# A change to a kernel

A Trainium2 kernel in raw Bass for eight cores. Each change is traced through the code before it is run; then its result is given, and at the end why.

## The inputs

From the reference program:

~~~python
kernel_name = 'mk_seq_preln_d1_jaxref_2048_768c83'
~~~

The reference program's inputs, by name, type and shape, before any split over the cores:

~~~text
L0_attn_hidden_states: float32 [4, 2048, 2048]
L0_attn_Wq_down: float32 [512, 2048]
L0_attn_bq_down: float32 [512]
L0_attn_Wkv_down: float32 [512, 2048]
L0_attn_bkv_down: float32 [512]
L0_attn_Wq_up: float32 [1024, 512]
L0_attn_bq_up: float32 [1024]
L0_attn_Wk_up: float32 [1024, 512]
L0_attn_bk_up: float32 [1024]
L0_attn_Wv_up: float32 [2048, 512]
L0_attn_bv_up: float32 [2048]
L0_attn_Wo: float32 [2048, 2048]
L0_attn_bo: float32 [2048]
L0_ffn_rms_weight: float32 [2048]
L0_ffn_router_w: float32 [2048, 8]
L0_ffn_w_gate: float32 [8, 2048, 1024]
L0_ffn_w_up: float32 [8, 2048, 1024]
L0_ffn_w_down: float32 [8, 1024, 2048]
L0_ffn_sw_gate: float32 [2048, 1024]
L0_ffn_sw_up: float32 [2048, 1024]
L0_ffn_sw_down: float32 [1024, 2048]
~~~

## The kernel

This version passes the check below. Parts that the changes do not touch are left out, as marked.

~~~python
import math
from contextlib import ExitStack
import numpy as np
import concourse.bass as bass
import concourse.mybir as mybir
from concourse.bass_utils import run_bass_kernel_spmd
F32 = mybir.dt.float32
BF16 = mybir.dt.bfloat16
U32 = mybir.dt.uint32
AF = mybir.ActivationFunctionType
ALU = mybir.AluOpType
AX = mybir.AxisListType
P = 128
H = 2048
LAT = 512
QHW = 1024
S = 2048
NTOK = 1024
NE = 8
NB = 31
NR = 23
SKIP = 65536.0
FF = 1024
MAGIC = 1.5 * 2 ** 23
EPS_LN = 1e-5
EPS_RMS = 1e-6
INV2PI = float(np.float32(1.0 / (2 * math.pi)))
TWOPI = float(np.float32(2 * math.pi))
SCL = 1.0 / math.sqrt(128.0)
LNB = math.log(10000.0) / 256.0
SBUF = [
    ("W2", [128, 8192], BF16, 17024),
    ("W1", [128, 8192], BF16, 33408),
    ("W3", [128, 4096], BF16, 189056),
    ("W4", [128, 4096], BF16, 197248),
    ("W5", [128, 8192], BF16, 123520),
    ("x_in", [128, 2048], F32, [49792, 57984, 66176]),
    ("x_ln", [128, 2048], BF16, [74368, 78464, 82560, 86656]),
    ("xT", [128, 8192], BF16, [90752, 107136]),
    ("kv_latT", [128, 2048], BF16, [139904, 144000, 148096, 152192]),
    ("q_latT", [128, 1024], BF16, [205440, 207488, 209536, 211584]),
    ("ck", [128, 2048], F32, [156288, 164480]),
    ("sk", [128, 2048], F32, [172672, 180864]),
    ("ttmp", [128, 2048], F32, 213632),
    ("th", [128, 192], F32, 221824),
    ("sn", [128, 192], F32, 222592),
    ("cs", [128, 192], F32, 223360),
    ("pos96", [128, 96], F32, 224128),
    ("K", [128, 2048], BF16, [17024, 21120, 25216, 29312, 33408, 37504, 41600, 45696, 66176, 70272, 74368, 78464, 82560, 86656, 90752, 94848]),
    ("q", [128, 1024], BF16, [49792, 51840, 53888, 55936, 57984, 60032, 62080, 64128, 98944, 100992, 103040, 105088, 107136, 109184, 111232, 113280]),
    ("ra", [128, 2048], F32, [115328, 213632]),
    ("sq", [128, 512], BF16, [221824, 222848, 223872, 224896]),
    ("V", [128, 8256], BF16, [189056, 205568]),
    ("bv_bc", [128, 512], F32, 222080),
    ("A_T", [128, 1024], BF16, [115328, 117376, 119424, 121472]),
    ("AO", [128, 16384], BF16, 156288),
    ("WoT", [128, 32768], BF16, 17024),
    ("x_ot", [128, 2048], F32, [189056, 197248]),
    ("bo_bc", [128, 2048], F32, 205440),
    ("h", [128, 2048], BF16, [213632, 217728]),
    ("hn", [128, 1024], F32, 221824),
    ("w_bc", [128, 2048], F32, 115328),
    ("hT", [128, 2048], BF16, [156288, 160384, 164480, 168576, 172672, 176768, 180864, 184960]),
    ("gu", [128, 4096], BF16, [123520, 131712, 139904, 148096, 82560, 90752, 98944, 107136]),
    ("dw", [128, 4096], BF16, [17024, 25216, 33408, 41600]),
    ("eo", [128, 2048], F32, [49792, 57984]),
    ("hg", [128, 2048], BF16, [66176, 70272]),
    ("hTr", [128, 2048], BF16, 74368),
    ("t1", [128, 512], F32, [78464, 80512]),
    ("a_tm", [128, 512], BF16, [221824, 222848]),
    ("aT", [128, 512], BF16, [223872, 224896]),
    ("tri", [128, 128], BF16, 205440),
    ("onesq", [128, 128], BF16, 205696),
    ("mx", [128, 8], F32, 205952),
    ("lgs", [128, 64], F32, 205984),
    ("pe", [128, 64], F32, 206240),
    ("rk", [128, 64], F32, 206496),
    ("rg", [128, 64], F32, 206752),
    ("maskf", [128, 64], F32, 207008),
    ("maskb", [128, 64], BF16, 207264),
    ("cmb", [128, 72], BF16, 207392),
    ("cw", [128, 64], F32, 207552),
    ("rkn", [128, 72], F32, 207808),
    ("nb", [128, 8], F32, 208096),
    ("cum", [128, 8], F32, 208128),
    ("sA", [128, 8], F32, 208160),
    ("sB", [128, 8], F32, 208192),
    ("slotA", [128, 8], U32, 208224),
    ("slotB", [128, 8], U32, 208256),
    ("srcA", [128, 16], F32, 208288),
    ("srcB", [128, 16], F32, 208352),
    ("iob", [128, 23], F32, 208416),
    ("io8", [128, 8], F32, 208512),
    ("eb", [128, 23], F32, 208544),
    ("skp", [128, 23], F32, 208640),
    ("eg", [128, 23], F32, 208736),
    ("ixg", [128, 184], U32, 208928),
    ("tabsb", [128, 46], F32, 210048),
    ("wsl", [128, 23], F32, 210240),
    ("tki", [128, 23], U32, 210336),
    ("ident_bf", [128, 128], BF16, 225920),
    ("ones_f32", [128, 128], F32, 226432),
    ("router_sb", [128, 128], BF16, 226944),
    ("selk", [128, 96], BF16, 227200),
    ("sel16", [128, 16], F32, 227392),
    ("bsel", [128, 16], F32, 227456),
    ("bqd", [128, 4], F32, 227520),
    ("bkvd", [128, 4], F32, 227552),
    ("bqup", [128, 8], F32, 227584),
    ("bkup", [128, 8], F32, 227616),
    ("stats6", [128, 24], F32, [227648, 227744]),
    ("mv", [128, 32], F32, 227840),
    ("ln_x", [128, 16], F32, 227968),
    ("rs_x", [128, 16], F32, 228032),
    ("nb_x", [128, 16], F32, 228096),
    ("nmx", [128, 8], F32, 228160),
    ("nm2", [128, 2], F32, 228192),
    ("ebias", [128, 16], F32, 228224),
    ("ifr", [128, 2], F32, 228288),
    ("c_pi2", [128, 1], F32, 228320),
    ("c_eps5", [128, 1], F32, 228352),
    ("r2", [128, 2], F32, [228416, 228448]),
    ("lg", [128, 64], F32, 228480),
    ("c_epsr", [128, 1], F32, 229280),
    ("sc_e", [128, 1], F32, 228832),
    ("sc_f", [128, 1], F32, 228864),
]
SEMS = """g_id g_const g_ident s_ifr v_tab v_ang s_sin g_tb g_tab
v_st v_mv s_ln s_r v_b s_xln t_tr v_tr s_tr t_lat s_lat
t_kq s_kq v_rp g_rp t_nu v_nr v_bd s_bnd v_bsel t_bnd v_ebias
t_v v_v t_s s_exp t_pv v_r2 v_ev
t_w v_w t_op v_op v_bn v_agg s_l2 s_r2 v_f2 g_xb s_hn v_wm t_h s_hs t_rt v_lg
v_nm s_pe g_tri v_rg v_mask t_rk v_rk v_slot v_tok
t_wf t_aT t_hT s_si s_hT s_eo v_a v_aT v_eo""".split()
LOADS = """bqd bkvd bqup bkup bv rmsw pos selk sel16 router w1 w2 w3 w4 w5 wo bo zo zh tab sc rb
x0 x1 x2 xo0 xo1 xs0 xs1 hs0 hs1
gu0 gu1 gu2 gu3 gu4 gu5 gu6 gu7 dw0 dw1 dw2 dw3 hg0 hg1 eo0 eo1""".split()
class Count:
    def __init__(self, h):
        self.h = h
        self.n = 0
    def up(self):
        self.n += 1
        return self.n
class Space:
    pass
def declare(nc, st):
    k = Space()
    d = {}
    def dram(name, shape, dt=F32, kind="ExternalInput"):
        d[name] = nc.dram_tensor(name, list(shape), dt, kind=kind)
    dram("x_perm", [S, H]); dram("pos96", [P, 96]); dram("selk", [P, 96]); dram("sel16", [12, 16])
    dram("wqdT", [H, LAT]); dram("wkvdT", [H, LAT])
    dram("wqupT", [LAT, QHW]); dram("wkupT", [LAT, QHW]); dram("wvupT", [LAT, H])
    dram("woT", [H, H])
    dram("bqd", [P, 4]); dram("bkvd", [P, 4]); dram("bqup", [P, 8]); dram("bkup", [P, 8])
    dram("bv", [1, H]); dram("bo", [1, H])
    dram("rmsw", [1, H]); dram("router", [H, NE])
    dram("rgu", [NE * 1024, 4096]); dram("rdn", [NE * 512, 4096])
    dram("sgu", [1024, 4096]); dram("sdn", [512, 4096])
    dram("zpad", [P, H]); dram("tab0", [NR * P, 2], U32)
    dram("out", [NTOK + P, H], F32, "ExternalOutput")
    dram("hd", [NTOK + P, H], BF16, "Internal"); dram("tab", [NR * P, 2], U32, "Internal")
    k.d = d
    t = {}
    for name, shape, dt, off in SBUF:
        if isinstance(off, list):
            t[name] = [nc.alloc_sbuf_tensor_at(f"{name}{i}", shape, dt, offset=o) for i, o in enumerate(off)]
        else:
            t[name] = nc.alloc_sbuf_tensor_at(name, shape, dt, offset=off)
    k.t = t
    k.PS0 = st.enter_context(nc.psum_tensor("PS0", [P, 2048], F32))
    k.PS1 = st.enter_context(nc.psum_tensor("PS1", [P, 2048], F32))
    k.PS0b = k.PS0.bitcast(BF16)
    k.PS1b = k.PS1.bitcast(BF16)
    k.bank = [k.PS0[:, b * 512:(b + 1) * 512] for b in range(4)] + [k.PS1[:, b * 512:(b + 1) * 512] for b in range(4)]
    k.s = {n: st.enter_context(nc.semaphore(n)) for n in SEMS}
    k.ld = {n: st.enter_context(nc.semaphore("d_" + n)) for n in LOADS}
    return k
def tensor_program(e, k):
    s, ld, t = k.s, k.ld, k.t
    PS0, PS1, PS0b, PS1b = k.PS0, k.PS1, k.PS0b, k.PS1b
    bank = k.bank
    e.wait_ge(s["g_ident"], 1)
    n_lat = 0
    def latent(g, m, W):
        nonlocal n_lat
        b = bank[n_lat % 4]
        if n_lat >= 4:
            e.wait_ge(s["s_lat"], n_lat - 3)
        for kk in range(16):
            mm = e.matmul(b[:, :], W[:, kk * LAT + m * P: kk * LAT + (m + 1) * P],
                          t["xT"][g % 2][:, kk * 512:(kk + 1) * 512], start=(kk == 0), stop=(kk == 15))
        mm.then_inc(s["t_lat"], 1)
        n_lat += 1
    for i in range(20):
        if i < 16:
            e.wait_ge(s["s_xln"], i + 1)
            if i >= 2:
                e.wait_ge(s["v_tr"], i - 1)
                e.wait_ge(s["s_tr"], i - 1)
            for wave in range(2):
                c0 = (i % 2) * 2048 + wave * 1024
                for kk in range(8):
                    c = wave * 8 + kk
                    tr = e.transpose(PS1b[:, c0 + kk * P: c0 + (kk + 1) * P],
                                     t["x_ln"][i % 4][:, c * P:(c + 1) * P], t["ident_bf"][:, :])
                tr.then_inc(s["t_tr"], 1)
        if i >= 4:
            g, m = (i - 4) // 4, i % 4
            if m == 0:
                e.wait_ge(s["v_tr"], 4 * g + 4)
                e.wait_ge(s["s_tr"], 4 * g + 4)
            if g == 0 and m == 0:
                e.wait_ge(ld["w2"], 16)
            latent(g, m, t["W2"])
            if g < 2:
                if g == 0 and m == 0:
                    e.wait_ge(ld["w1"], 16)
                latent(g, m, t["W1"])
    e.wait_ge(ld["w4"], 16)
    e.wait_ge(ld["w3"], 16)
    e.wait_ge(ld["selk"], 16)
    def norms(u):
        ct, j = divmod(u, 4)
        e.wait_ge(s["s_kq"], u + 1)
        if j == 0 and ct >= 2:
            e.wait_ge(s["v_nr"], ct - 1)
        nb = bank[6 + ct % 2]
        e.matmul(nb[0:12, :], t["selk"][:, j * 12:(j + 1) * 12], t["sq"][2 * (u % 2)][:, :],
                 start=(j == 0), stop=False)
        e.matmul(nb[0:12, :], t["selk"][:, (j + 4) * 12:(j + 5) * 12], t["sq"][2 * (u % 2) + 1][:, :],
                 start=False, stop=(j == 3)).then_inc(s["t_nu"], 1)
    for u in range(24):
        ct, j = divmod(u, 4)
        if ct < 4:
            W, lat, c0 = t["W4"], t["kv_latT"], ct * 512
        else:
            W, lat, c0 = t["W3"], t["q_latT"], (ct - 4) * 512
        if u == 0:
            e.wait_ge(s["s_lat"], 24)
        if u >= 3:
            e.wait_ge(s["v_rp"], u - 2)
        for which in range(2):
            jj = j + 4 * which
            for kk in range(4):
                mm = e.matmul(bank[2 * (u % 3) + which][:, :], W[:, kk * QHW + jj * P: kk * QHW + (jj + 1) * P],
                              lat[kk][:, c0:c0 + 512], start=(kk == 0), stop=(kk == 3))
# ... lines 249 to 253 left out
    def values(n):
        grp, tc = divmod(n, 16)
        b = bank[4 + n % 4] if n < 16 else bank[7]
        if n == 0:
            e.wait_ge(ld["w5"], 16)
            e.wait_ge(s["v_rp"], 24)
            e.wait_ge(s["s_kq"], 24)
            e.wait_ge(s["v_nr"], 6)
        if n >= 4:
            e.wait_ge(s["v_v"], n - 3 if n < 16 else n)
        for kk in range(4):
            mm = e.matmul(b[:, :], t["kv_latT"][kk][:, tc * P:(tc + 1) * P],
                          t["W5"][:, kk * H + grp * 512: kk * H + (grp + 1) * 512], start=(kk == 0), stop=(kk == 3))
        mm.then_inc(s["t_v"], 1)
    def scores(g):
        R, jp = divmod(g, 8)
        h, qt = divmod(R, 2)
        if g >= 2:
            e.wait_ge(s["s_exp"], g - 1)
        for kc in (2 * jp, 2 * jp + 1):
            mm = e.matmul(bank[2 * (g % 2) + kc % 2][:, :], t["K"][h][:, kc * P:(kc + 1) * P],
                          t["q"][h][:, qt * 512:(qt + 1) * 512], start=True, stop=True)
        mm.then_inc(s["t_s"], 1)
    def weigh(g):
# ... lines 278 to 282 left out
        for pair in range(2):
# ... lines 284 to 286 left out
            for kc in (2 * jp, 2 * jp + 1):
                for qc in (2 * pair, 2 * pair + 1):
                    o = (qc % 2) * 129
                    a0 = (kc % 2) * 512 + qc * P
                    mm = e.matmul(b[:, o:o + 129], t["A_T"][g % 4][:, a0:a0 + P],
                                  t["V"][(h // 4) % 2][:, (h % 4) * 2064 + kc * 129:(h % 4) * 2064 + (kc + 1) * 129],
                                  start=(kc == 0 and qc % 2 == 0), stop=(kc == 15),
                                  skip_group_check=True)
        mm.then_inc(s["t_pv"], 1)
    for n in range(16):
        values(n)
# ... lines 298 to 309 left out
    def rows_t(j):
        for wave in range(2):
            for kk in range(8):
                c = wave * 8 + kk
                tr = e.transpose(PS1b[:, wave * 1024 + kk * P: wave * 1024 + (kk + 1) * P],
                                 t["AO"][:, j * H + c * P: j * H + (c + 1) * P], t["ident_bf"][:, :])
            tr.then_inc(s["t_w"], 1)
    def h_t(i):
        if i >= 1:
            e.wait_ge(s["v_lg"], i)
        e.wait_ge(s["v_wm"], 2 * i + 2)
        for wave in range(2):
            for kk in range(8):
                c = wave * 8 + kk
                tr = e.transpose(PS1b[:, 2048 + wave * 1024 + kk * P: 2048 + wave * 1024 + (kk + 1) * P],
                                 t["h"][i % 2][:, c * P:(c + 1) * P], t["ident_bf"][:, :])
            tr.then_inc(s["t_h"], 1)
    def logits(i):
        e.wait_ge(s["s_hs"], 2 * i + 2)
        for kk in range(16):
            mm = e.matmul(PS1[:, 1024:1032], t["hT"][i][:, kk * P:(kk + 1) * P],
                          t["router_sb"][:, kk * 8:(kk + 1) * 8], start=(kk == 0), stop=(kk == 15))
        mm.then_inc(s["t_rt"], 1)
    e.wait_ge(s["v_ev"], 64)
    rows_t(0)
    e.wait_ge(ld["wo"], 32)
    e.wait_ge(ld["router"], 16)
    for j in range(8):
        for nsl in range(4):
# ... lines 339 to 367 left out
    for i in range(NB):
        r = i - 8
        nth = 16 if i < 8 else 16 * (i - 6)
        tok = t["hT"][i] if i < 8 else t["hTr"]
        if i == 2:
            e.wait_ge(s["v_rk"], 1)
        for half in range(2):
# ... lines 375 to 380 left out
            for kk in range(16):
# ... lines 382 to 386 left out
                if kk % 4 == 0:
                    e.wait_ge(ld[f"gu{c}"], nth)
                W = t["gu"][c]
                w0 = (kk % 4) * 1024
# ... lines 391 to 398 left out
        if i == 1:
            e.wait_ge(s["v_mask"], 1)
            e.wait_ge(s["g_tri"], 1)
            e.matmul(PS0[:, 512:576], t["tri"][:, :], t["maskb"][:, :], start=True, stop=False)
            e.matmul(PS0[:, 512:576], t["onesq"][:, :], t["cmb"][:, 0:64], start=False, stop=True)
            e.matmul(PS0[:, 576:584], t["onesq"][:, :], t["cmb"][:, 64:72],
                     start=True, stop=True).then_inc(s["t_rk"], 1)
# ... lines 406 to 424 left out
def vector_program(e, k):
    s, ld, t = k.s, k.ld, k.t
    PS0, PS1, PS0b, PS1b = k.PS0, k.PS1, k.PS0b, k.PS1b
    bank = k.bank
    def small_angles():
        tab = Count(s["v_tab"])
        th, sn, cs = t["th"], t["sn"], t["cs"]
        e.wait_ge(ld["pos"], 16)
        e.wait_ge(s["s_ifr"], 1)
        for c in range(2):
            e.tensor_scalar(th[:, c * 96:(c + 1) * 96], t["pos96"][:, :], t["ifr"][:, c:c + 1], None,
                            ALU.mult).then_inc(tab.h, 1)
            tab.up()
        e.wait_ge(tab.h, tab.n)
        e.tensor_scalar(sn[:, :], th[:, :], INV2PI, None, ALU.mult).then_inc(tab.h, 1)
        tab.up()
        e.tensor_scalar(cs[:, :], th[:, :], INV2PI, 0.25, ALU.mult, ALU.add).then_inc(tab.h, 1)
        e.wait_ge(tab.h, tab.up())
        e.tensor_scalar(sn[:, :], sn[:, :], MAGIC, -MAGIC, ALU.add, ALU.add).then_inc(tab.h, 1)
        tab.up()
        e.tensor_scalar(cs[:, :], cs[:, :], MAGIC, -MAGIC, ALU.add, ALU.add).then_inc(tab.h, 1)
        e.wait_ge(tab.h, tab.up())
        e.scalar_tensor_tensor(sn[:, :], sn[:, :], -TWOPI, th[:, :], ALU.mult, ALU.add).then_inc(tab.h, 1)
        tab.up()
        e.scalar_tensor_tensor(cs[:, :], cs[:, :], -TWOPI, th[:, :], ALU.mult, ALU.add).then_inc(tab.h, 1)
        e.wait_ge(tab.h, tab.up())
        e.tensor_scalar(sn[:, :], sn[:, :], 3.141591, -3.141591, ALU.min, ALU.max).then_inc(tab.h, 1)
        tab.up()
        e.tensor_scalar(cs[:, :], cs[:, :], 1.570795, -4.712387, ALU.min, ALU.max).then_inc(tab.h, 1)
        e.wait_ge(tab.h, tab.up())
        e.engine_nop().then_inc(s["v_ang"], 1)
    st = Count(s["v_st"])
    def stats(i):
        buf = t["x_in"][i % 3]
        e.wait_ge(ld[f"x{i % 3}"], 16 * (i // 3 + 1))
        for gi in range(4):
            e.bn_stats(t["stats6"][i % 2][:, gi * 6:(gi + 1) * 6],
                       buf[:, gi * 512:(gi + 1) * 512]).then_inc(st.h, 1)
            st.up()
        e.wait_ge(st.h, st.n)
        e.bn_aggr(t["mv"][:, 2 * i:2 * i + 2],
                  t["stats6"][i % 2][:, :].rearrange("p (g x) -> p g x", x=3)).then_inc(s["v_mv"], 1)
        e.wait_ge(s["v_mv"], i + 1)
    def shift(i):
        e.wait_ge(s["s_r"], i + 1)
        e.scalar_tensor_tensor(t["nb_x"][:, i:i + 1], t["mv"][:, 2 * i:2 * i + 1], -1.0, t["rs_x"][:, i:i + 1],
                               ALU.mult, ALU.mult).then_inc(s["v_b"], 1)
    def half_tr(i):
        e.wait_ge(s["t_tr"], 2 * i + 1)
        g, tc = divmod(i, 4)
        if g >= 2 and tc == 0:
            e.wait_ge(s["t_lat"], 8 if g == 2 else 16)
        e.tensor_copy(t["xT"][g % 2][:, 0:4096].rearrange("p (k c) -> p k c", c=512)[:, :, tc * P:(tc + 1) * P],
                      PS1b[:, (i % 2) * 2048:(i % 2) * 2048 + 1024].rearrange("p (k c) -> p k c", c=P)
                      ).then_inc(s["v_tr"], 1)
# ... lines 480 to 488 left out
    for u in range(24):
        ct, j = divmod(u, 4)
        bias_t = t["bkup"] if ct < 4 else t["bqup"]
        c0 = (ct if ct < 4 else ct - 4) * 512
        ck, sk = t["ck"][j % 2][:, c0:c0 + 512], t["sk"][j % 2][:, c0:c0 + 512]
        A, B = bank[2 * (u % 3)], bank[2 * (u % 3) + 1]
        ra = t["ra"][u % 2]
        if u == 0:
            e.wait_ge(s["g_tab"], 4)
            e.wait_ge(ld["bkup"], 16)
            e.wait_ge(ld["bqup"], 16)
        if u >= 2:
            e.wait_ge(s["g_rp"], u - 1)
# ... lines 502 to 522 left out
    e.wait_ge(s["s_bnd"], 2)
    e.wait_ge(ld["sel16"], 16)
    e.tensor_scalar(t["bsel"][0:12, :], t["sel16"][0:12, :], t["nm2"][0:12, 0:1], -1.01 * SCL,
                    ALU.mult, ALU.mult).then_inc(s["v_bsel"], 1)
    for b in range(2):
# ... lines 528 to 531 left out
    def values(n):
        grp, tc = divmod(n, 16)
        b = bank[4 + n % 4] if n < 16 else bank[7]
        if tc == 0:
            e.wait_ge(ld["bv"], 16 * (grp + 1))
        e.wait_ge(s["t_v"], n + 1)
        e.tensor_tensor(t["V"][grp % 2][:, :].rearrange("p (h x) -> p h x", x=2064)[:, :, tc * 129: tc * 129 + 128],
                        b[:, :].rearrange("p (h x) -> p h x", x=P),
                        t["bv_bc"][:, :].rearrange("p (h x) -> p h x", x=P), ALU.add).then_inc(s["v_v"], 1)
# ... lines 541 to 544 left out
    def settle(R):
        h, qt = divmod(R, 2)
        e.wait_ge(s["t_pv"], 8 * R + 8)
        for pair in range(2):
            b = bank[4 + (2 * R + pair) % 3][:, 0:258].rearrange("p (c x) -> p c x", x=129)
            r2 = t["r2"][pair]
            e.reciprocal(r2[:, :], b[:, :, 128]).then_inc(s["v_r2"], 1)
            e.wait_ge(s["v_r2"], 2 * R + pair + 1)
            a0 = (qt * 4 + 2 * pair) * H
            e.tensor_tensor(t["AO"][:, a0:a0 + 2 * H].rearrange("p (c x) -> p c x", x=H)[:, :, h * P:(h + 1) * P],
                            b[:, :, 0:128], r2[:, :].unsqueeze(2).to_broadcast([P, 2, P]),
                            ALU.mult).then_inc(s["v_ev"], 1)
# ... lines 557 to 563 left out
    def rows_t(j):
        for wave in range(2):
            e.wait_ge(s["t_w"], 2 * j + wave + 1)
            if wave == 0:
                e.wait_ge(s["t_w"], 2 * j + 2)
            e.tensor_copy(t["AO"][:, j * H + wave * 1024: j * H + (wave + 1) * 1024],
                          PS1b[:, wave * 1024:(wave + 1) * 1024]).then_inc(s["v_w"], 1)
    def logits(i):
        e.wait_ge(s["t_rt"], i + 1)
        e.tensor_copy(t["lg"][:, i * 8:(i + 1) * 8], PS1[:, 1024:1032]).then_inc(s["v_lg"], 1)
    rows_t(0)
    bn = Count(s["v_bn"])
    for j in range(8):
# ... lines 577 to 594 left out
        for hf in range(2):
            h0 = hf * 1024
            e.wait_ge(s["s_hn"], 2 * j + hf + 1)
            if hf == 0 and j == 0:
                e.wait_ge(ld["rmsw"], 16)
            if hf == 0 and j >= 2:
                e.wait_ge(s["t_h"], 2 * j - 2)
# ... lines 602 to 606 left out
    def tiles(name):
        return t[name][:, 0:64].rearrange("p (t e) -> p t e", e=8)
    def over_e(name):
        return t[name][:, :].unsqueeze(2).to_broadcast([P, 8, 8])
    def over_t(name):
        return t[name][:, :].unsqueeze(1).to_broadcast([P, 8, 8])
    def less_max():
        e.wait_ge(s["v_lg"], 8)
        e.tensor_reduce(t["mx"][:, :], tiles("lg"), AX.X, ALU.max).then_inc(rg.h, 1)
        e.wait_ge(rg.h, rg.up())
        e.tensor_tensor(tiles("lgs"), tiles("lg"), over_e("mx"), ALU.subtract).then_inc(s["v_nm"], 1)
    def choose():
# ... lines 619 to 621 left out
        for d in range(1, 8):
# ... lines 623 to 627 left out
            e.wait_ge(rg.h, rg.up())
        e.tensor_scalar(t["maskf"][:, :], t["rk"][:, :], 2.0, None, ALU.is_lt).then_inc(rg.h, 1)
        rg.up()
        e.tensor_scalar(t["maskb"][:, :], t["rk"][:, :], 2.0, None, ALU.is_lt).then_inc(rg.h, 1)
        rg.up()
        e.memset(t["cmb"][:, 0:8], 0.0).then_inc(rg.h, 1)
# ... lines 634 to 646 left out
    def place():
# ... lines 648 to 660 left out
        e.wait_ge(rg.h, rg.up())
        e.tensor_scalar(t["nb"][:, :], t["nb"][:, :], 128.0, None, ALU.mult).then_inc(rg.h, 1)
        e.wait_ge(rg.h, rg.up())
        e.tensor_tensor(tiles("rk"), tiles("rkn"), over_t("nb"), ALU.add).then_inc(rg.h, 1)
# ... lines 665 to 690 left out
        rg.up()
        e.tensor_scalar(t["eb"][:, :], t["iob"][:, :], t["cum"][:, 0:1], None, ALU.is_ge).then_inc(rg.h, 1)
        e.wait_ge(rg.h, rg.up())
        for x in range(1, 8):
            e.scalar_tensor_tensor(t["eb"][:, :], t["iob"][:, :], t["cum"][:, x:x + 1], t["eb"][:, :],
                                   ALU.is_ge, ALU.add).then_inc(rg.h, 1)
            e.wait_ge(rg.h, rg.up())
        e.tensor_scalar(t["eb"][:, :], t["eb"][:, :], 7.0, None, ALU.min).then_inc(rg.h, 1)
        e.wait_ge(rg.h, rg.up())
        e.memset(t["skp"][:, 0:1], 0.0).then_inc(rg.h, 1)
        rg.up()
        e.tensor_tensor(t["skp"][:, 1:NR], t["eb"][:, 1:NR], t["eb"][:, 0:NR - 1], ALU.is_equal).then_inc(rg.h, 1)
        e.wait_ge(rg.h, rg.up())
        e.tensor_scalar(t["skp"][:, :], t["skp"][:, :], SKIP, None, ALU.mult).then_inc(rg.h, 1)
        e.wait_ge(rg.h, rg.up())
        e.scalar_tensor_tensor(t["eg"][:, :], t["eb"][:, :], 128.0, t["skp"][:, :], ALU.mult, ALU.add).then_inc(rg.h, 1)
# ... lines 707 to 712 left out
    for i in range(NB):
# ... lines 714 to 729 left out
        if i < 8:
            e.tensor_copy(t["eo"][i % 2][:, 1024:2048], PS1[:, 1024:2048]).then_inc(s["v_eo"], 1)
        else:
            e.tensor_scalar(t["eo"][i % 2][:, 1024:2048], PS1[:, 1024:2048], t["wsl"][:, i - 8:i - 7], None,
                            ALU.mult).then_inc(s["v_eo"], 1)
        if i == 0:
# ... lines 736 to 739 left out
        if i == 5:
            e.wait_ge(ld["rb"], 16)
            tab = t["tabsb"][:, :].rearrange("p (b x) -> p b x", x=2)
            e.tensor_copy(t["wsl"][:, :], tab[:, :, 1]).then_inc(rg.h, 1)
            e.wait_ge(rg.h, rg.up())
            e.tensor_copy(t["tki"][:, :], t["tabsb"].bitcast(U32)[:, :].rearrange("p (b x) -> p b x", x=2)[:, :, 0]).then_inc(s["v_tok"], 1)
def scalar_program(e, k):
    s, ld, t = k.s, k.ld, k.t
# ... lines 748 to 752 left out
    def latents(g, m):
        nonlocal n_lat
        for side in range(2 if g < 2 else 1):
            e.wait_ge(s["t_lat"], n_lat + 1)
            bias_t, out = (t["bkvd"], t["kv_latT"]) if side == 0 else (t["bqd"], t["q_latT"])
            e.activation(out[m][:, g * 512:(g + 1) * 512], bank[n_lat % 4][:, :], AF.Identity,
                         bias=bias_t[:, m:m + 1]).then_inc(s["s_lat"], 1)
            n_lat += 1
    def half_tr(i):
        e.wait_ge(s["t_tr"], 2 * i + 2)
        g, tc = divmod(i, 4)
        if g >= 2 and tc == 0:
            e.wait_ge(s["t_lat"], 8 if g == 2 else 16)
        e.activation(t["xT"][g % 2][:, 4096:8192].rearrange("p (k c) -> p k c", c=512)[:, :, tc * P:(tc + 1) * P],
                     PS1b[:, (i % 2) * 2048 + 1024:(i % 2) * 2048 + 2048].rearrange("p (k c) -> p k c", c=P),
                     AF.Identity).then_inc(s["s_tr"], 1)
    e.wait_ge(ld["bkvd"], 16)
    e.wait_ge(ld["bqd"], 16)
    for i in range(20):
        if i < 16:
# ... lines 773 to 792 left out
    for u in range(24):
        ct, j = divmod(u, 4)
        bias_t = t["bkup"] if ct < 4 else t["bqup"]
        out = t["K"] if ct < 4 else t["q"]
        c0 = (ct if ct < 4 else ct - 4) * 512
        if u == 0:
            e.wait_ge(s["g_tab"], 4)
            e.wait_ge(ld["bkup"], 16)
            e.wait_ge(ld["bqup"], 16)
        e.wait_ge(s["t_kq"], u + 1)
        if u >= 2:
            e.wait_ge(s["t_nu"], u - 1)
        for which in range(2):
# ... lines 806 to 815 left out
    for g in range(256):
        h = g // 16
        e.wait_ge(s["t_s"], g + 1)
        if g >= 4:
            e.wait_ge(s["t_pv"], g - 3)
        e.activation(t["A_T"][g % 4][:, :], PS0[:, (g % 2) * 1024:(g % 2 + 1) * 1024], AF.Exp,
                     bias=t["ebias"][:, h:h + 1], scale=SCL).then_inc(s["s_exp"], 1)
# ... lines 823 to 836 left out
    def h_t(i):
        for wave in range(2):
            e.wait_ge(s["t_h"], 2 * i + wave + 1)
            e.activation(t["hT"][i][:, wave * 1024:(wave + 1) * 1024],
                         PS1b[:, 2048 + wave * 1024: 2048 + (wave + 1) * 1024],
                         AF.Identity).then_inc(s["s_hs"], 1)
# ... lines 843 to 846 left out
    for i in range(NB):
# ... lines 848 to 863 left out
        if r < 0:
            e.activation(t["eo"][i % 2][:, 0:1024], PS1[:, 0:1024], AF.Identity).then_inc(s["s_eo"], 1)
            if i == 0:
                e.wait_ge(s["v_nm"], 1)
                e.activation(t["pe"][:, :], t["lgs"][:, :], AF.Exp).then_inc(s["s_pe"], 1)
        else:
            if r == 0:
                e.wait_ge(s["v_tok"], 1)
            e.activation(t["eo"][i % 2][:, 0:1024], PS1[:, 0:1024], AF.Identity,
                         scale=t["wsl"][:, r:r + 1]).then_inc(s["s_eo"], 1)
def sync_program(e, k):
    s, ld, t, d = k.s, k.ld, k.t, k.d
    e.dma_start(out=t["x_in"][0][:, :], in_=d["x_perm"][0:P, :]).then_inc(ld["x0"], 16)
    e.dma_start(out=t["bkvd"][:, :], in_=d["bkvd"][:, :]).then_inc(ld["bkvd"], 16)
    e.dma_start(out=t["bqd"][:, :], in_=d["bqd"][:, :]).then_inc(ld["bqd"], 16)
    e.dma_start(out=t["pos96"][:, :], in_=d["pos96"][:, :]).then_inc(ld["pos"], 16)
    for i in range(1, 16):
        if i >= 3:
            e.wait_ge(s["s_xln"], i - 2)
        e.dma_start(out=t["x_in"][i % 3][:, :], in_=d["x_perm"][i * P:(i + 1) * P, :]).then_inc(ld[f"x{i % 3}"], 16)
        if i == 3:
            e.dma_start(out=t["bqup"][:, :], in_=d["bqup"][:, :]).then_inc(ld["bqup"], 16)
            e.dma_start(out=t["bkup"][:, :], in_=d["bkup"][:, :]).then_inc(ld["bkup"], 16)
            e.dma_start(out=t["sel16"][0:12, :], in_=d["sel16"][:, :]).then_inc(ld["sel16"], 16)
    e.dma_start(out=d["out"][NTOK:NTOK + P, :], in_=d["zpad"][:, :]).then_inc(ld["zo"], 16)
    e.dma_start(out=d["tab"][:, :], in_=d["tab0"][:, :]).then_inc(ld["tab"], 16)
    for grp in range(4):
        if grp == 0:
            e.wait_ge(s["t_nu"], 24)
        else:
            e.wait_ge(s["v_v"], 16 * grp)
        e.dma_start(out=t["bv_bc"][:, :],
                    in_=d["bv"][0:1, grp * 512:(grp + 1) * 512].partition_broadcast(P)).then_inc(ld["bv"], 16)
    e.wait_ge(s["t_pv"], 192)
    for i in range(2):
        e.dma_start(out=t["x_ot"][i][:, :], in_=d["x_perm"][i * P:(i + 1) * P, :]).then_inc(ld[f"xo{i}"], 16)
    e.wait_ge(s["t_pv"], 256)
    e.dma_start(out=t["bo_bc"][:, :], in_=d["bo"][0:1, :].partition_broadcast(P)).then_inc(ld["bo"], 16)
    e.dma_start(out=t["w_bc"][:, :], in_=d["rmsw"][0:1, :].partition_broadcast(P)).then_inc(ld["rmsw"], 16)
    for j in range(10):
        if 1 <= j <= 8:
            i = j - 1
            e.wait_ge(s["v_wm"], 2 * i + 2)
            e.dma_start(out=d["hd"][i * P:(i + 1) * P, :], in_=t["h"][i % 2][:, :]).then_inc(ld[f"hs{i % 2}"], 16)
        if 1 <= j and j + 1 < 8:
            i = j + 1
            e.wait_ge(s["s_hn"], 2 * j)
            e.wait_ge(ld[f"xs{i % 2}"], 16 * (i // 2))
            e.dma_start(out=t["x_ot"][i % 2][:, :], in_=d["x_perm"][i * P:(i + 1) * P, :]).then_inc(ld[f"xo{i % 2}"], 16)
        if j < 8:
            e.wait_ge(s["v_op"], 4 * j + 4)
            e.dma_start(out=d["out"][j * P:(j + 1) * P, :], in_=t["x_ot"][j % 2][:, :]).then_inc(ld[f"xs{j % 2}"], 16)
    e.wait_ge(ld["sc"], 16 * 16)
    e.dma_start(out=t["tabsb"].bitcast(U32)[:, :].rearrange("p (b x) -> p b x", x=2),
                in_=d["tab"].rearrange("(b p) x -> p b x", p=P)).then_inc(ld["rb"], 16)
def gpsimd_program(e, k):
    s, ld, t, d = k.s, k.ld, k.t, k.d
    e.memset(t["ident_bf"][:, :], 0.0).then_inc(s["g_id"], 1)
    e.iota(t["ifr"][:, :], [[P, 2]], base=0, channel_multiplier=1, allow_small_or_imprecise_dtypes=True)
    e.memset(t["c_eps5"][:, :], 1e-5)
    e.memset(t["c_pi2"][:, :], math.pi / 2)
    e.memset(t["c_epsr"][:, :], EPS_LN * EPS_RMS).then_inc(s["g_const"], 1)
    e.wait_ge(s["g_id"], 1)
    e.affine_select(out=t["ident_bf"][:, :], in_=t["ident_bf"][:, :], pattern=[[-1, P]],
                    compare_op=ALU.not_equal, fill=1.0, base=0, channel_multiplier=1).then_inc(s["g_ident"], 1)
    e.memset(t["ones_f32"][:, :], 1.0)
    e.wait_ge(ld["x0"], 16)
    e.dma_start(out=t["W2"][:, :].rearrange("p (k m) -> p k m", m=LAT),
                in_=d["wkvdT"].rearrange("(k p) m -> p k m", p=P)).then_inc(ld["w2"], 16)
    e.dma_start(out=t["W1"][:, :].rearrange("p (k m) -> p k m", m=LAT),
                in_=d["wqdT"].rearrange("(k p) m -> p k m", p=P)).then_inc(ld["w1"], 16)
    e.wait_ge(s["s_sin"], 2)
    tb = Count(s["g_tb"])
    def wide(name, c, fine):
        if fine:
            return t[name][:, c * 96 + 32:(c + 1) * 96].unsqueeze(1).to_broadcast([P, 32, 64])
        return t[name][:, c * 96:c * 96 + 32].unsqueeze(2).to_broadcast([P, 32, 64])
    def grid(tile):
        return tile[:, :].rearrange("p (a b) -> p a b", b=64)
    def table(c):
        for out, x0, x1, y0, y1, op in ((t["ck"][c], "cs", "cs", "sn", "sn", ALU.subtract),
                                        (t["sk"][c], "sn", "cs", "cs", "sn", ALU.add)):
            e.tensor_tensor(grid(out), wide(x0, c, 0), wide(x1, c, 1), ALU.mult).then_inc(tb.h, 1)
            tb.up()
            e.tensor_tensor(grid(t["ttmp"]), wide(y0, c, 0), wide(y1, c, 1), ALU.mult).then_inc(tb.h, 1)
            e.wait_ge(tb.h, tb.up())
            e.tensor_tensor(out[:, :], out[:, :], t["ttmp"][:, :], op).then_inc(s["g_tab"], 1)
            e.wait_ge(s["g_tab"], 2 * c + (1 if op == ALU.subtract else 2))
    table(0)
    e.wait_ge(s["s_xln"], 9)
    e.dma_start(out=t["W4"][:, :].rearrange("p (k m) -> p k m", m=QHW),
                in_=d["wkupT"].rearrange("(k p) m -> p k m", p=P)).then_inc(ld["w4"], 16)
    e.dma_start(out=t["selk"][:, :], in_=d["selk"][:, :]).then_inc(ld["selk"], 16)
    table(1)
    e.wait_ge(s["s_xln"], 14)
    e.dma_start(out=t["W3"][:, :].rearrange("p (k m) -> p k m", m=QHW),
                in_=d["wqupT"].rearrange("(k p) m -> p k m", p=P)).then_inc(ld["w3"], 16)
    e.dma_start(out=t["W5"][:, :].rearrange("p (k m) -> p k m", m=H),
                in_=d["wvupT"].rearrange("(k p) m -> p k m", p=P)).then_inc(ld["w5"], 16)
    e.dma_start(out=t["router_sb"][:, :].rearrange("p (k e) -> p k e", e=NE),
                in_=d["router"].rearrange("(k p) e -> p k e", p=P)).then_inc(ld["router"], 16)
    for u in range(24):
        ct, j = divmod(u, 4)
        out = t["K"] if ct < 4 else t["q"]
        c0 = (ct if ct < 4 else ct - 4) * 512
        ra = t["ra"][u % 2]
        e.wait_ge(s["v_rp"], u + 1)
        e.tensor_tensor(out[8 + j][:, c0:c0 + 512], ra[:, 0:512], ra[:, 512:1024], ALU.subtract)
        e.tensor_tensor(out[12 + j][:, c0:c0 + 512], ra[:, 1024:1536], ra[:, 1536:2048], ALU.add).then_inc(s["g_rp"], 1)
    e.dma_start(out=d["hd"][NTOK:NTOK + P, :], in_=d["zpad"][:, :]).then_inc(ld["zh"], 16)
    wo = t["WoT"][:, :].rearrange("p (k m) -> p k m", m=H)
    wod = d["woT"].rearrange("(k p) m -> p k m", p=P)
    e.wait_ge(s["t_pv"], 128)
    e.dma_start(out=wo[:, 0:12, :], in_=wod[:, 0:12, :]).then_inc(ld["wo"], 16)
    e.wait_ge(s["t_pv"], 192)
    e.dma_start(out=wo[:, 12:16, :], in_=wod[:, 12:16, :]).then_inc(ld["wo"], 16)
    e.wait_ge(s["t_v"], 64)
    for c in range(4):
        e.dma_start(out=t["gu"][c][:, :], in_=d["sgu"][c * P:(c + 1) * P, :]).then_inc(ld[f"gu{c}"], 16)
    e.wait_ge(s["t_pv"], 256)
    for c in range(4, 8):
        e.dma_start(out=t["gu"][c][:, :], in_=d["sgu"][c * P:(c + 1) * P, :]).then_inc(ld[f"gu{c}"], 16)
    e.wait_ge(ld["bo"], 16)
    for j in range(8):
        e.wait_ge(ld[f"xo{j % 2}"], 16 * (j // 2 + 1))
        e.tensor_add(t["x_ot"][j % 2][:, :], t["x_ot"][j % 2][:, :], t["bo_bc"][:, :]).then_inc(s["g_xb"], 1)
    e.wait_ge(s["t_op"], 32)
    for q in range(4):
        e.dma_start(out=t["dw"][q][:, :], in_=d["sdn"][q * P:(q + 1) * P, :]).then_inc(ld[f"dw{q}"], 16)
    e.wait_ge(s["g_xb"], 8)
    e.memset(t["onesq"][:, :], 1.0)
    e.memset(t["tri"][:, :], 1.0).then_inc(s["g_id"], 1)
    e.wait_ge(s["g_id"], 2)
    e.affine_select(out=t["tri"][:, :], in_=t["tri"][:, :], pattern=[[1, P]],
                    compare_op=ALU.is_gt, fill=0.0, base=0, channel_multiplier=-1)
    e.iota(t["rk"][:, :].rearrange("p (t e) -> p t e", e=8), [[0, 8], [1, 8]], base=0, channel_multiplier=0,
           allow_small_or_imprecise_dtypes=True)
    e.iota(t["iob"][:, :], [[1, NR]], base=0, channel_multiplier=0, allow_small_or_imprecise_dtypes=True)
    e.iota(t["io8"][:, :], [[NE * P, 8]], base=0, channel_multiplier=1, allow_small_or_imprecise_dtypes=True)
    e.iota(t["srcA"].bitcast(U32)[:, :].rearrange("p (t x) -> p t x", x=2)[:, :, 0], [[P, 8]], base=0,
           channel_multiplier=1)
    e.iota(t["srcB"].bitcast(U32)[:, :].rearrange("p (t x) -> p t x", x=2)[:, :, 0], [[P, 8]], base=0,
           channel_multiplier=1).then_inc(s["g_tri"], 1)
    def give(i):
        e.wait_ge(s["s_eo"], i + 1)
        e.wait_ge(s["v_eo"], i + 1)
        if i >= 1:
            e.wait_ge(ld[f"eo{(i - 1) % 2}"], 16 * ((i - 1) // 2 + 1))
        if i < 8:
            e.dma_start(out=d["out"][i * P:(i + 1) * P, :], in_=t["eo"][i % 2][:, :],
                        accum_op=ALU.add).then_inc(ld[f"eo{i % 2}"], 16)
        else:
            e.indirect_dma_start(out=d["out"][:, :],
                                 out_offset=bass.IndirectOffsetOnAxis(ap=t["tki"][:, i - 8:i - 7], axis=0),
                                 in_=t["eo"][i % 2][:, :], in_offset=None,
                                 compute_op=ALU.add).then_inc(ld[f"eo{i % 2}"], 16)
    lim_gu = e.to_reg(NE * 1024 - 1)
    lim_dn = e.to_reg(NE * 512 - 1)
    for c in range(2):
        e.wait_ge(ld[f"xs{c}"], 16 * 4)
    e.wait_ge(ld["zo"], 16)
    for i in range(NB):
        if i >= 1:
            give(i - 1)
        if i == 2:
            e.wait_ge(s["v_slot"], 1)
            e.wait_ge(ld["tab"], 16)
            for tc in range(8):
                for slot, src in ((t["slotA"], t["srcA"]), (t["slotB"], t["srcB"])):
                    e.indirect_dma_start(out=d["tab"][:, :],
                                         out_offset=bass.IndirectOffsetOnAxis(ap=slot[:, tc:tc + 1], axis=0),
                                         in_=src.bitcast(U32)[:, 2 * tc:2 * tc + 2],
                                         in_offset=None).then_inc(ld["sc"], 16)
        if i == 6:
            e.wait_ge(s["v_tok"], 1)
            e.wait_ge(ld["zh"], 16)
            for c in range(2):
                e.wait_ge(ld[f"hs{c}"], 16 * 4)
        n = i + 2
        if 8 <= n < NB:
            if i >= 8:
                e.wait_ge(s["t_hT"], 2 * (i - 8) + 2)
            e.indirect_dma_start(out=t["hg"][n % 2][:, :], out_offset=None, in_=d["hd"][:, :],
                                 in_offset=bass.IndirectOffsetOnAxis(ap=t["tki"][:, n - 8:n - 7], axis=0),
                                 ).then_inc(ld[f"hg{n % 2}"], 16)
        if 8 <= i + 1 < NB:
            b = i + 1 - 8
            for c in range(8):
                e.wait_ge(s["t_wf"], 12 * i + c + 1)
                e.indirect_dma_start(out=t["gu"][c][:, :], out_offset=None, in_=d["rgu"][:, :],
                                     in_offset=bass.IndirectOffsetOnAxis(ap=t["ixg"][:, c * NR + b:c * NR + b + 1], axis=0),
                                     bounds_check=lim_gu, oob_is_err=False).then_inc(ld[f"gu{c}"], 16)
            for q in range(4):
                e.wait_ge(s["t_wf"], 12 * i + 9 + q)
                e.indirect_dma_start(out=t["dw"][q][:, :], out_offset=None, in_=d["rdn"][:, :],
                                     in_offset=bass.IndirectOffsetOnAxis(ap=t["ixg"][:, q * NR + b:q * NR + b + 1], axis=0),
                                     bounds_check=lim_dn, oob_is_err=False).then_inc(ld[f"dw{q}"], 16)
    give(NB - 1)
    e.wait_ge(ld["eo0"], 16 * 16)
    e.wait_ge(ld["eo1"], 16 * 15)
def build():
    nc = bass.Bass("TRN2", target_bir_lowering=False)
    st = ExitStack()
    k = declare(nc, st)
    with nc.Block() as block:
        @block.tensor
        def _(e):
            tensor_program(e, k)
        @block.vector
        def _(e):
            vector_program(e, k)
        @block.scalar
        def _(e):
            scalar_program(e, k)
        @block.sync
        def _(e):
            sync_program(e, k)
        @block.gpsimd
        def _(e):
            gpsimd_program(e, k)
    return nc
def _expert_rows(gate, up):
    n = gate.shape[0]
    both = np.stack([gate.reshape(n, 4, 4, P, 2, 512), up.reshape(n, 4, 4, P, 2, 512)], axis=5)
    return both.transpose(4, 1, 0, 3, 2, 5, 6).reshape(n * 1024, 4096)
def _down_rows(down):
    n = down.shape[0]
    return down.reshape(n, 4, 2, P, H).transpose(1, 0, 3, 2, 4).reshape(n * 512, 4096)
def _host_inputs(args):
    x = np.ascontiguousarray(args["L0_attn_hidden_states"], dtype=np.float32)
    com = {
        "wqdT": np.ascontiguousarray(args["L0_attn_Wq_down"].T),
        "wkvdT": np.ascontiguousarray(args["L0_attn_Wkv_down"].T),
        "wqupT": np.ascontiguousarray(args["L0_attn_Wq_up"].T),
        "wkupT": np.ascontiguousarray(args["L0_attn_Wk_up"].T),
        "wvupT": np.ascontiguousarray(args["L0_attn_Wv_up"].T),
        "woT": np.ascontiguousarray(args["L0_attn_Wo"].T),
        "bqd": np.ascontiguousarray(args["L0_attn_bq_down"].reshape(4, P).T),
        "bkvd": np.ascontiguousarray(args["L0_attn_bkv_down"].reshape(4, P).T),
        "bqup": np.ascontiguousarray(args["L0_attn_bq_up"].reshape(8, P).T),
        "bkup": np.ascontiguousarray(args["L0_attn_bk_up"].reshape(8, P).T),
        "bv": np.ascontiguousarray(args["L0_attn_bv_up"].reshape(1, H)),
        "bo": np.ascontiguousarray(args["L0_attn_bo"].reshape(1, H)),
        "rmsw": np.ascontiguousarray(args["L0_ffn_rms_weight"].reshape(1, H)),
        "router": np.ascontiguousarray(args["L0_ffn_router_w"]),
        "rgu": _expert_rows(np.asarray(args["L0_ffn_w_gate"]), np.asarray(args["L0_ffn_w_up"])),
        "rdn": _down_rows(np.asarray(args["L0_ffn_w_down"])),
        "sgu": _expert_rows(np.asarray(args["L0_ffn_sw_gate"])[None], np.asarray(args["L0_ffn_sw_up"])[None]),
        "sdn": _down_rows(np.asarray(args["L0_ffn_sw_down"])[None]),
        "zpad": np.zeros((P, H), dtype=np.float32),
    }
    for k, v in com.items():
        com[k] = np.ascontiguousarray(v, dtype=np.float32)
    tab0 = np.zeros((NR * P, 2), dtype=np.uint32)
    tab0[:, 0] = NTOK + np.arange(NR * P) % P
    com["tab0"] = tab0
    selk = np.zeros((P, 8, 12), dtype=np.float32)
    sel16 = np.zeros((12, 16), dtype=np.float32)
    for j in range(8):
        selk[:, j, j] = 1.0
        selk[:, j, 8 + j % 4] = 1.0
        sel16[j, j] = 1.0
        sel16[8 + j % 4, 8 + j] = 1.0
    com["selk"], com["sel16"] = selk.reshape(P, 96), sel16
    in_maps = []
    for c in range(8):
        b, qh = c // 2, c % 2
        m = dict(com)
        own, other = qh * NTOK, (1 - qh) * NTOK
        m["x_perm"] = np.concatenate([x[b, own:own + NTOK], x[b, other:other + NTOK]])
        pos = np.concatenate([own + 64 * np.arange(16), other + 64 * np.arange(16), np.arange(64)])
        m["pos96"] = np.tile(pos.astype(np.float32), (P, 1))
        in_maps.append(m)
    return in_maps
_NC_CACHE = [None]
def kernel(**inputs):
    in_maps = _host_inputs(inputs)
    if _NC_CACHE[0] is None:
        _NC_CACHE[0] = build()
    nc = _NC_CACHE[0]
    res = run_bass_kernel_spmd(nc, in_maps, core_ids=list(range(8)))
    out = np.empty((4, S, H), dtype=np.float32)
    for c in range(8):
        b, qh = c // 2, c % 2
        out[b, qh * NTOK:(qh + 1) * NTOK] = np.asarray(res.results[c]["out"])[:NTOK]
    return out
~~~

## The check

Each version is built for the chip and then run in the instruction-level simulator with its race detector on. The run must end, and the outputs must be finite and agree with the reference within bounds. A version can fail by a data race, a semaphore race, a deadlock, NaN or inf, wrong values, a read of memory that it has not written, or a refusal by the build. The simulator fills memory that was never written with NaN and refuses most reads of bytes that still belong to an earlier tile.

## Change 1, to the kernel above

~~~diff
--- before.py
+++ after.py
@@ -19,6 +19,7 @@
 NE = 8
 NB = 31
 NR = 23
+NCAST = 6
 SKIP = 65536.0
 FF = 1024
 MAGIC = 1.5 * 2 ** 23
@@ -132,7 +133,7 @@
 t_w v_w t_op v_op v_bn v_agg s_l2 s_r2 v_f2 g_xb s_hn v_wm t_h s_hs t_rt v_lg
 v_nm s_pe g_tri v_rg v_mask t_rk v_rk v_slot v_tok
 t_wf t_aT t_hT s_si s_hT s_eo v_a v_aT v_eo""".split()
-LOADS = """bqd bkvd bqup bkup bv rmsw pos selk sel16 router w1 w2 w3 w4 w5 wo bo zo zh tab sc rb
+LOADS = """bqd bkvd bqup bkup bv rmsw pos selk sel16 router w1 w2 w3 w4 w5 wo bo zo zh tab sc rb pc
 x0 x1 x2 xo0 xo1 xs0 xs1 hs0 hs1
 gu0 gu1 gu2 gu3 gu4 gu5 gu6 gu7 dw0 dw1 dw2 dw3 hg0 hg1 eo0 eo1""".split()
 class Count:
@@ -160,6 +161,7 @@
     dram("sgu", [1024, 4096]); dram("sdn", [512, 4096])
     dram("zpad", [P, H]); dram("tab0", [NR * P, 2], U32)
     dram("out", [NTOK + P, H], F32, "ExternalOutput")
+    dram("gub", [NCAST * 1024, 4096], BF16, "Internal")
     dram("hd", [NTOK + P, H], BF16, "Internal"); dram("tab", [NR * P, 2], U32, "Internal")
     k.d = d
     t = {}
@@ -962,6 +964,11 @@
                 in_=d["wvupT"].rearrange("(k p) m -> p k m", p=P)).then_inc(ld["w5"], 16)
     e.dma_start(out=t["router_sb"][:, :].rearrange("p (k e) -> p k e", e=NE),
                 in_=d["router"].rearrange("(k p) e -> p k e", p=P)).then_inc(ld["router"], 16)
+    def cast(lo, hi):
+        for r in range(lo, hi):
+            if r >= 2:
+                e.wait_ge(ld["pc"], 16 * (r - 1))
+            e.dma_start(out=d["gub"][r * P:(r + 1) * P, :], in_=d["rgu"][r * P:(r + 1) * P, :]).then_inc(ld["pc"], 16)
     for u in range(24):
         ct, j = divmod(u, 4)
         out = t["K"] if ct < 4 else t["q"]
@@ -970,16 +977,22 @@
         e.wait_ge(s["v_rp"], u + 1)
         e.tensor_tensor(out[8 + j][:, c0:c0 + 512], ra[:, 0:512], ra[:, 512:1024], ALU.subtract)
         e.tensor_tensor(out[12 + j][:, c0:c0 + 512], ra[:, 1024:1536], ra[:, 1536:2048], ALU.add).then_inc(s["g_rp"], 1)
+        if u % 3 == 2:
+            cast(u // 3, u // 3 + 1)
     e.dma_start(out=d["hd"][NTOK:NTOK + P, :], in_=d["zpad"][:, :]).then_inc(ld["zh"], 16)
+    cast(8, 22)
     wo = t["WoT"][:, :].rearrange("p (k m) -> p k m", m=H)
     wod = d["woT"].rearrange("(k p) m -> p k m", p=P)
     e.wait_ge(s["t_pv"], 128)
     e.dma_start(out=wo[:, 0:12, :], in_=wod[:, 0:12, :]).then_inc(ld["wo"], 16)
+    cast(22, 25)
     e.wait_ge(s["t_pv"], 192)
     e.dma_start(out=wo[:, 12:16, :], in_=wod[:, 12:16, :]).then_inc(ld["wo"], 16)
     e.wait_ge(s["t_v"], 64)
     for c in range(4):
         e.dma_start(out=t["gu"][c][:, :], in_=d["sgu"][c * P:(c + 1) * P, :]).then_inc(ld[f"gu{c}"], 16)
+    e.wait_ge(s["t_pv"], 256)
+    cast(25, 27)
     e.wait_ge(s["t_pv"], 256)
     for c in range(4, 8):
         e.dma_start(out=t["gu"][c][:, :], in_=d["sgu"][c * P:(c + 1) * P, :]).then_inc(ld[f"gu{c}"], 16)
@@ -987,6 +1000,7 @@
     for j in range(8):
         e.wait_ge(ld[f"xo{j % 2}"], 16 * (j // 2 + 1))
         e.tensor_add(t["x_ot"][j % 2][:, :], t["x_ot"][j % 2][:, :], t["bo_bc"][:, :]).then_inc(s["g_xb"], 1)
+        cast(27 + j, 28 + j)
     e.wait_ge(s["t_op"], 32)
     for q in range(4):
         e.dma_start(out=t["dw"][q][:, :], in_=d["sdn"][q * P:(q + 1) * P, :]).then_inc(ld[f"dw{q}"], 16)
@@ -1018,6 +1032,7 @@
                                  in_=t["eo"][i % 2][:, :], in_offset=None,
                                  compute_op=ALU.add).then_inc(ld[f"eo{i % 2}"], 16)
     lim_gu = e.to_reg(NE * 1024 - 1)
+    lim_gub = e.to_reg(NCAST * 1024 - 1)
     lim_dn = e.to_reg(NE * 512 - 1)
     for c in range(2):
         e.wait_ge(ld[f"xs{c}"], 16 * 4)
@@ -1025,6 +1040,8 @@
     for i in range(NB):
         if i >= 1:
             give(i - 1)
+        if i < 6:
+            cast(35 + (NCAST * 8 - 35) * i // 6, 35 + (NCAST * 8 - 35) * (i + 1) // 6)
         if i == 2:
             e.wait_ge(s["v_slot"], 1)
             e.wait_ge(ld["tab"], 16)
@@ -1037,6 +1054,7 @@
         if i == 6:
             e.wait_ge(s["v_tok"], 1)
             e.wait_ge(ld["zh"], 16)
+            e.wait_ge(ld["pc"], 16 * 8 * NCAST)
             for c in range(2):
                 e.wait_ge(ld[f"hs{c}"], 16 * 4)
         n = i + 2
@@ -1050,9 +1068,10 @@
             b = i + 1 - 8
             for c in range(8):
                 e.wait_ge(s["t_wf"], 12 * i + c + 1)
-                e.indirect_dma_start(out=t["gu"][c][:, :], out_offset=None, in_=d["rgu"][:, :],
+                src, lim = (d["gub"], lim_gub) if c < NCAST else (d["rgu"], lim_gu)
+                e.indirect_dma_start(out=t["gu"][c][:, :], out_offset=None, in_=src[:, :],
                                      in_offset=bass.IndirectOffsetOnAxis(ap=t["ixg"][:, c * NR + b:c * NR + b + 1], axis=0),
-                                     bounds_check=lim_gu, oob_is_err=False).then_inc(ld[f"gu{c}"], 16)
+                                     bounds_check=lim, oob_is_err=False).then_inc(ld[f"gu{c}"], 16)
             for q in range(4):
                 e.wait_ge(s["t_wf"], 12 * i + 9 + q)
                 e.indirect_dma_start(out=t["dw"][q][:, :], out_offset=None, in_=d["rdn"][:, :],
~~~

### Trace

1. The diff, in order.
- `NCAST = 6`, a new constant.
- `LOADS` gains `pc`, one more DMA semaphore.
- `declare` adds `gub`, [6144, 4096] BF16, Internal DRAM.
- `gpsimd_program` gains `cast(lo, hi)`: DRAM-to-DRAM copies of 128 rows from `rgu` to `gub`, each adding 16 to `pc`, with a wait on `pc` for r >= 2.
- Calls to `cast`: one per third trip of the u loop (r 0–7), then 8–21, 22–24, 25–26 (with an additional `t_pv` wait of 256), one per trip of the `g_xb` loop (27–34), and the rest in trips 0–5 of the NB loop.
- `lim_gub` is a new register, 6143.
- A wait `pc >= 16 * 8 * NCAST` at i == 6.
- The expert gathers for c < 6 read `gub` with `lim_gub`; c = 6 and 7 still read `rgu`.

2. Do the casts cover all 48 blocks exactly once? The u loop calls at u = 2, 5, ..., 23, giving r = 0, 1, ..., 7. Next come 8..21, 22..24 and 25..26. The j loop gives 27..34. In the NB loop the bounds are 35 + 13*i//6: 35, 37, 39, 41, 43, 45, 48. Trip 0 casts 35 and 36; trip 5 casts 45, 46 and 47. The total is 48 blocks of 128 rows, which is 6144 rows. Coverage is complete.

3. Do the gather indices point at the same rows? `_expert_rows` transposes to (half, k group, expert, P, 4, 2, 512), so a row of `rgu` is c*1024 + expert*128 + p. Rows 0–6143 are therefore exactly c = 0..5 for all eight experts. `io8` is built with step `NE * P` = 1024 and `channel_multiplier=1`, consistent with that order. The largest valid index for c = 5 is 5120 + 896 + 127 = 6143, equal to `lim_gub`. A skipped block adds 65536, beyond either limit, and `oob_is_err=False` keeps the old weights. The lines that form `ixg` are left out, but `ixg` is unchanged. Addressing agrees.

4. Are the operands legal? The cast copies F32 to BF16 and is issued from `e` = gpsimd. The Trainium skill's DMA page ties a casting DMA to SWDGE, which is this queue. The gathers from `gub` move BF16 to BF16 into `gu`, so they need no cast, and indirect DMAs also belong to this queue. Rounding F32 to BF16 happens once in either version, so values should match. SBUF does not grow.

5. Is `gub` fully written before its first read? The first gather needs 8 <= i + 1, so i = 7. At i == 6 the queue runs `e.wait_ge(ld["pc"], 16 * 8 * NCAST)`, 768, equal to 48 * 16, and no 49th increment exists. Only the complete set can meet that value. The read after write on `gub` closes with this line. The source `rgu` is never written.

6. Can the casts block the program? Each wait in `cast` depends only on casts issued earlier on the same queue: at r = 2, two have been issued, possible total 32, wait 16. At r = 47, 47 were issued, total 752, wait 736. Each is reachable without another engine. The additional `t_pv >= 256` stands directly before the existing identical wait, and its producers (weights of attention) need `WoT` in no printed line. The placements in the `g_xb` loop merely delay later adds. No cycle appears.

7. Which increments can meet the wait inside `cast`? The lines are `e.wait_ge(ld["pc"], 16 * (r - 1))` and `.then_inc(ld["pc"], 16)`. For r = 0 and r = 1 nothing is waited on, so both copies can be in flight. At r = 2 the wait is for 16. Copy 0 alone meets it, copy 1 alone meets it, or a mixture of their per-engine +1 writes meets it. Is there an order between copies 0 and 1? The issue points are u = 2 and u = 5, with a `v_rp` wait between; that wait concerns VectorE and not the copy. Each copy reads 2 MiB and writes 1 MiB, so overlap is plausible.

8. Does the queue itself order them? The Trainium skill's DMA page says completion is not FIFO: two DMAs through one engine are not ordered, and two DMAs in flight sharing a semaphore let a later one's early engine completions fill an earlier one's count. It advises one semaphore per in-flight slot. So the wait of 16 does not identify copy 0.

9. A middle trip: at r = 22, casts 0–21 have been issued, total 352, wait 336. The previous wait, at r = 21, was for 320 with 336 possible, which leaves casts 19 and 20 unresolved between them; cast 21 then adds a third candidate. The ambiguity repeats on every trip up to r = 47. Only the 768 wait is exact.

10. Does the ambiguous wait protect data? The blocks r*P..(r+1)*P are disjoint, and nothing relies on an individual cast. The wait serves as a throttle. Memory is therefore ordered despite it; the defect is in the semaphore use, which the check treats as its own failure.

11. How do the neighbours use shared DMA semaphores? `wo` has two increments and one printed wait on the full 32; `sc` has sixteen and a wait on 256. `eo` is split by parity, and `give` waits for the previous write before issuing the next, so the same-parity write from two trips earlier is already complete. `pc` differs: partial counts are waited on while two copies are open.

12. Weighing. Coverage, indices, legality and the first read of `gub` all hold, so wrong values and unwritten reads are not expected. The finding is `e.wait_ge(ld["pc"], 16 * (r - 1))`, met first at r = 2 with casts 0 and 1 both able to supply the 16. The forecast is a semaphore race reported there; the residual chance of passing rests on a detector that takes the two copies on one queue as ordered.

Verdict before the run: it fails with a semaphore race (chance of passing: 23 in 100).

### Result

The version failed with a semaphore race.

~~~text
SemaphoreRace: Pool (I-13205) waits for semaphore $194 d_pc >= 16, which can be met by Pool (I-13185) (incremented it to 16) and also by Pool (I-13195) (incremented it to 32): on hardware the wait may pass after either.
~~~

## Trying a fix

Step 7 found this fault: wait I-13205 is cast 2's `d_pc >= 16`, while I-13185 and I-13195 are casts 0 and 1, either able to supply the 16. Each parity needs its own semaphore, so that only one cast per semaphore is ever in flight.

~~~diff
--- before.py
+++ after.py
@@ -134,5 +134,5 @@
 v_nm s_pe g_tri v_rg v_mask t_rk v_rk v_slot v_tok
 t_wf t_aT t_hT s_si s_hT s_eo v_a v_aT v_eo""".split()
-LOADS = """bqd bkvd bqup bkup bv rmsw pos selk sel16 router w1 w2 w3 w4 w5 wo bo zo zh tab sc rb pc
+LOADS = """bqd bkvd bqup bkup bv rmsw pos selk sel16 router w1 w2 w3 w4 w5 wo bo zo zh tab sc rb pc0 pc1
 x0 x1 x2 xo0 xo1 xs0 xs1 hs0 hs1
 gu0 gu1 gu2 gu3 gu4 gu5 gu6 gu7 dw0 dw1 dw2 dw3 hg0 hg1 eo0 eo1""".split()
@@ -968,6 +968,6 @@
         for r in range(lo, hi):
             if r >= 2:
-                e.wait_ge(ld["pc"], 16 * (r - 1))
-            e.dma_start(out=d["gub"][r * P:(r + 1) * P, :], in_=d["rgu"][r * P:(r + 1) * P, :]).then_inc(ld["pc"], 16)
+                e.wait_ge(ld[f"pc{r % 2}"], 16 * (r // 2))
+            e.dma_start(out=d["gub"][r * P:(r + 1) * P, :], in_=d["rgu"][r * P:(r + 1) * P, :]).then_inc(ld[f"pc{r % 2}"], 16)
     for u in range(24):
         ct, j = divmod(u, 4)
@@ -1055,6 +1055,6 @@
             e.wait_ge(s["v_tok"], 1)
             e.wait_ge(ld["zh"], 16)
-            e.wait_ge(ld["pc"], 16 * 8 * NCAST)
             for c in range(2):
+                e.wait_ge(ld[f"pc{c}"], 16 * 4 * NCAST)
                 e.wait_ge(ld[f"hs{c}"], 16 * 4)
         n = i + 2
~~~

Before cast r, its semaphore holds exactly r // 2 earlier increments of 16, and the wait asks for all of them, so no other cast can meet it. Each parity has 24 casts, 384 in all, equal to 16 * 4 * NCAST, so both waits at i == 6 are reachable and still cover all of `gub`. One more semaphore is used. The remaining risk is a fault the first report hid, in the DRAM copies or the gathers from `gub`; none is visible. Chance of passing: 90 in 100.

The patched version passed the check.

The pass confirms the split: each wait on `pc0` or `pc1` asks for everything issued on it, so the patch cures the fault; it was not run on a chip. It gives up a little freedom: an early finish of cast r-1 no longer stands in for cast r-2. Two casts may still be open, and all 48 remain. Nothing shows that the throttle itself is needed, and no other printed place needs mending.

## Why change 1 failed

The rule that decides is in the message: a wait for a count races when copies that nothing orders can each supply the last of that count, so that it may pass with either one unfinished. A wait for everything issued is safe. The Trainium skill's DMA page agrees: copies on one queue are not ordered in completion, and a later one's engine completions can fill an earlier one's count.

Before the change there was no `pc`, and the expert gathers read `rgu`, which the kernel never writes.

For the data only the checker objects: the 48 blocks are disjoint, and `16 * 8 * NCAST` is the full count, met before any gather from `gub`. Whether the looser throttle would strain Pool's descriptor rings is not settled (not run).

The trace in hindsight. Steps 7 and 8 decided it: no wait on `pc` before r = 2, and no completion order on the queue.

Step 6 is false in "stands directly before the existing identical wait": `cast(25, 27)` stands between the two. Step 9 is false in "leaves casts 19 and 20 unresolved": at r = 21, 320 of 336 in whole copies means 20 of 21, and the missing one could be any of 0 to 20. Its "third candidate" falls with that: at r = 22 any of casts 0 to 21 may be the one missing. Neither changes the cause.

Step 6's remark on attention's producers rests on partly left-out `weigh`. The result settles step 12's doubt: the detector does not take the increments of these two copies on one queue as ordered for this wait. The patched version, with coverage and addressing unchanged, passed.

To carry over. When DMA copies are added with a throttle on one shared semaphore, count the copies open at each wait; a threshold below everything issued so far does not say which copy finished, even on one queue, unless the copies it leaves out were issued only after the counted ones had finished.
